# A change to a kernel

A Trainium2 kernel in raw Bass. Each change is traced through the code before it is run; then its result is given, and at the end why.

## The inputs

From the reference program:

~~~python
kernel_name = 'mk_xattn_seq_d4_seqx_r8_6295c4'
~~~

The reference program's inputs, by name, type and shape:

~~~text
x: float32 [4, 256, 512]
ctx_4096: float32 [4, 64, 512]
fside_BxSxS_0: float32 [4, 256, 256]
mask_BxS2_ik0: int32 [4, 64]
L0_xattn_lora_B: float32 [8, 512, 64]
L0_xattn_router_W: float32 [8, 512]
L0_xattn_router_b: float32 [8]
L1_xattn_Wq: float32 [512, 512]
L1_xattn_bq: float32 [512]
L1_xattn_Wk: float32 [512, 512]
L1_xattn_bk: float32 [512]
L1_xattn_Wv: float32 [512, 512]
L1_xattn_bv: float32 [512]
L1_xattn_Wo: float32 [512, 512]
L1_xattn_bo: float32 [512]
L1_xattn_ln_g: float32 [512]
L1_xattn_ln_b: float32 [512]
~~~

## The kernel

This version passes the check below. Parts that the changes do not touch are left out, as marked.

~~~python
from contextlib import ExitStack
import concourse.bass as bass
from concourse import mybir
ALU = mybir.AluOpType
ACT = mybir.ActivationFunctionType
F32 = mybir.dt.float32
F32R = mybir.dt.float32r
BF16 = mybir.dt.bfloat16
I32 = mybir.dt.int32
U32 = mybir.dt.uint32
AX_X = mybir.AxisListType.X
P = 128
B, S, H = 4, 256, 512
V = 64
NH, HD = 32, 16
NE, R = 8, 64
KC = H // P
ST = S // P
HC = P // HD
NBLK, LAYERS = 4, 2
TOPK = 8
SLOPE = 0.01
LORA_SCALE = 32.0 / R
QK_SCALE = HD ** -0.5
MASKED = -1e30
TAKEN = -2.0 ** 127
NAN_LIMIT = 1e4
LN_EPS = 1e-5
PART = 2 * HD
STACKED = 3 * PART + 4
SLOTS = 4
SLOT = 1024
def tile_order():
    order = [("square", 0, 0), ("distance", 0, 0), ("lora_a", 0, 0), ("router", 0, 0), ("distance", 0, 1),
             ("keys", 0, 0), ("mixed", 0, 0), ("update", 0, 0), ("values", 0, 0), ("query", 0, 0)]
    for b in range(B - 1):
        n = b + 1
        order += [("rows", b, 0), ("adjacency", b, 0), ("lora_a", n, 0), ("scores", b, 0), ("scores", b, 1),
                  ("square", n, 0), ("router", n, 0), ("scores", b, 2), ("scores", b, 3), ("distance", n, 0),
                  ("mixed", n, 0), ("shift", b, 0), ("update", n, 0), ("weights", b, 0), ("weights", b, 1)]
        order += [("output", b - 1, 0)] * (b > 0)
        order += [("weights", b, 2), ("distance", n, 1), ("attend", b, 0), ("weights", b, 3), ("query", n, 0),
                  ("attend", b, 1)]
    b = B - 1
    order += [("rows", b, 0), ("adjacency", b, 0)] + [("scores", b, i) for i in range(4)]
    order += [("wp", 0, 0), ("shift", b, 0), ("wp", 1, 0), ("spread", 0, 0), ("output", b - 1, 0),
              ("weights", b, 0), ("weights", b, 1), ("weights", b, 2), ("attend", b, 0), ("weights", b, 3),
              ("attend", b, 1), ("wp", 2, 0), ("spread", 1, 0), ("output", b, 0), ("spread", 2, 0),
              ("wp", 0, 1), ("wp", 3, 0), ("spread", 0, 1), ("wp", 1, 1), ("spread", 3, 0), ("wp", 2, 1),
              ("spread", 1, 1), ("wp", 3, 1), ("spread", 2, 1), ("spread", 3, 1)]
    return order
def xattn_graph_kernel(nc, xT, ctx, ctxT, mask, maskT, fsideT, lora_BT, router_WT, router_b,
                       WqT, bq_cols, WkT, bk_cols, WvT, bv, WoT, bo, ln_g, ln_b, out):
    order = tile_order()
# ... lines 55 to 59 left out
    with stack:
        front = ExitStack()
        def sb(name, shape, dt=F32, where=stack):
            return where.enter_context(nc.sbuf_tensor(name, shape, dt))
        def sem(name):
            return stack.enter_context(nc.semaphore(name))
        points = sb("points", [P, B, ST, H])
        adj = sb("adj", [P, B, KC, H], F32R)
        ident = sb("ident", [P, P])
        ident_wide = sb("ident_wide", [P, (2 * KC - 1) * P], BF16)
        ident_h = ident_wide[:, (KC - 1) * P:KC * P]
        def fb(name, shape, dt=F32):
            return sb(name, shape, dt, front)
        def under(*tensors):
            with ExitStack() as early:
                return [sb(name, shape, dt, early) for name, shape, dt in tensors]
# ... lines 76 to 94 left out
        wk, wv = under(("wk", [P, KC, H], F32), ("wv", [P, KC, H], F32))
        k_blk_hi = fb("k_blk_hi", [P, KC, HC, V], F32R)
        k_stack = fb("k_stack", [P, NH // 2, 2, V], F32R)
        sums, = under(("sums", [P, SLOT], F32))
        mixT_lo = fb("mixT_lo", [P, KC, S], F32R)
        loraB_raw, = under(("loraB_raw", [P, KC, H], F32))
        v_blk = fb("v_blk", [P, NH // 2, P])
        wq_raw, = under(("wq_raw", [P, KC, H], F32))
        q_stack = fb("q_stack", [P, NH // 2, S], F32R)
        ctx_t, bv_all = under(("ctx_t", [P, KC, B * V], F32), ("bv_all", [P, H], F32))
        attT = fb("attT", [P, KC, S])
        inv_sums = fb("inv_sums", [P, KC, S])
        sums_in = fb("sums_in", [V, V])
        inv_out = fb("inv_out", [V, V])
        shiftT = fb("shiftT", [2 * NH, S], F32R)
        shift = fb("shift", [P, ST, NH])
        lg = fb("lg", [P, ST, NE])
# ... lines 112 to 116 left out
        kT_hi = fb("kT_hi", [P, KC, B * V], F32R)
        kT_lo = adj[:, B - 1, :, 0:B * V]
        v_rows = fb("v_rows", [P, B // 2, H])
        k_full, k_part = under(("k_full", [P, KC, B * V], F32), ("k_part", [P, KC, B * V], F32))
        probT = fb("probT", [P, 2, 4 * S])
        half_neg = fb("half_neg", [V, V + 1])
        bo_all = fb("bo_all", [P, H])
        g_all = fb("g_all", [P, H])
# ... lines 125 to 156 left out
        psum = [stack.enter_context(nc.psum_tensor(f"slot{k}", [P, SLOT], F32)) for k in range(SLOTS)]
        loads = {}
        def load_sem(name):
            loads[name] = sem(f"load_{name}")
            return loads[name]
# ... lines 162 to 185 left out
        k_ready = sem("k_ready")
# ... lines 187 to 195 left out
        vblk_ready = sem("vblk_ready")
        row_ready = sem("row_ready")
        shift_ready = sem("shift_ready")
        shift_hi = sem("shift_hi")
        shift_lo = sem("shift_lo")
        prob_ready = sem("prob_ready")
        att_read = sem("att_read")
        sums_stored = sem("sums_stored")
        sums_loaded = sem("sums_loaded")
        inv_ready = sem("inv_ready")
        inv_stored = sem("inv_stored")
        inv_loaded = sem("inv_loaded")
        last_inv = sem("last_inv")
        att_ready = sem("att_ready")
        sq_ready = sem("sq_ready")
        raw_ready = sem("raw_ready")
# ... lines 212 to 221 left out
        vblk_consts = sem("vblk_consts")
# ... lines 223 to 240 left out
        def slot(key):
            return psum[use_of[key] % SLOTS]
        u_slot = [psum[(len(order) + k) % SLOTS] for k in (0, 1)]
        y_slot = [psum[(len(order) + k) % SLOTS] for k in (2, 3)]
        def wait_full(eng, *key):
            n = use_of[key]
            eng.wait_ge(slot_full[n % SLOTS], n // SLOTS + 1)
        read_by = {
# ... lines 249 to 252 left out
            "query": (q_ready, lambda b, i: KC * (b + 1)), "rows": (row_ready, lambda b, i: b + 1),
            "scores": (shift_ready, lambda b, i: 4 * b + i + 1), "shift": (shift_lo, lambda b, i: b + 1),
            "weights": (prob_ready, lambda b, i: KC * b + i + 1),
            "attend": (att_read, lambda b, i: 3 * (2 * b + i + 1)),
            "adjacency": (adj_ready, lambda b, i: b + 1), "output": (sum_ready, lambda b, i: ST * (b + 1)),
            "wp": (u_lo_ready, lambda b, i: wp_no[b, i] + 1),
            "spread": (points_ready, lambda b, i: spread_no[b, i] + 1),
        }
        def wait_read(eng, n):
            kind, b, i = order[n]
            done, count = read_by[kind]
            eng.wait_ge(done, count(b, i))
        def full(ins, *key):
            ins.then_inc(slot_full[use_of[key] % SLOTS], 1)
        def loaded(eng, name, count=1):
            eng.wait_ge(loads[name], 16 * count)
        def chain(eng, step):
            count = [0]
            def link(ins):
                count[0] += 1
                ins.then_inc(step, 1)
                eng.wait_ge(step, count[0])
            return link
        bounce = [nc.dram_tensor(f"{name}_bounce", (2 * B, 2, HC // 2, 2 * S), F32, kind="Internal").ap()
                  for name in ("sums", "inv")]
        k_bounce = [nc.dram_tensor(f"k_{part}_bounce", (KC, P, B, V), F32, kind="Internal").ap()
                    for part in ("hi", "lo")]
        def stack_keys(eng, b):
            for part, which in enumerate((0, 1, 0)):
                for a in range(2):
                    row = PART * part + HD * a
                    src = k_bounce[which].rearrange("c (j a d) b v -> b a d (c j) v", a=2, d=HD)[b, a]
                    eng.dma_start(k_stack[row:row + HD, :, a, :].bitcast(F32), src)\
                       .then_inc(next_k_stacked if b else k_stacked, 16)
        def stack_queries(eng, part, q):
            for j in range(HC // 2):
                eng.dma_start(q_stack[PART * part:PART * (part + 1), j::HC // 2, :].bitcast(F32),
                              q[PART * j:PART * (j + 1)].bitcast(F32))\
                   .then_inc(q_stacked, 16)
        block = stack.enter_context(nc.Block())
        @block.sync
        def _(sp):
            def load(dst, src, name):
                sp.dma_start(dst, src).then_inc(loads[name], 16)
            def chunks(w):
                return w.rearrange("(c p) n -> p c n", p=P)
            def load_x(b):
                load(x_in[:], xT.rearrange("(c p) (b s) -> b p c s", p=P, b=B)[b], f"x{b}")
            def load_xyz(b):
                load(xyz[0:V, :], ctx[b], f"xyz{b}")
                load(xyz_n[0:V, :], ctx[b], f"xyz{b}")
# ... lines 304 to 315 left out
            load(wo[:], chunks(WoT), "wo")
            load(g_all[:], ln_g.unsqueeze(0).broadcast_to([P, H]), "ln")
            load(b_all[:], ln_b.unsqueeze(0).broadcast_to([P, H]), "ln")
            def move_sums(b, i):
                k = 2 * b + i
                there, back = bounce[0][k], bounce[1][k]
                sp.wait_ge(att_read, 3 * k + 1)
                sp.dma_start(there.rearrange("g h (c s) -> h c g s", c=2),
                             sums[V:2 * V:HD].rearrange("h (c g s) -> h c g s", c=2, g=2)).then_inc(sums_stored, 16)
                sp.wait_ge(sums_stored, 16 * (k + 1))
                if k >= 1:
                    sp.wait_ge(inv_ready, k)
                sp.dma_start(sums_in[:], there.rearrange("g h (k n) -> (g h k) n", n=V)).then_inc(sums_loaded, 16)
                sp.wait_ge(inv_ready, k + 1)
                sp.dma_start(back.rearrange("g h (k n) -> (g h k) n", n=V), inv_out[:]).then_inc(inv_stored, 16)
                sp.wait_ge(inv_stored, 16 * (k + 1))
                if b >= 1:
                    sp.wait_ge(att_ready, b)
                sp.dma_start(inv_sums[:, 2 * i:2 * i + 2].rearrange("p c s -> p (c s)"),
                             back.rearrange("g h n -> (g h) n").unsqueeze(1).broadcast_to([HC, HD, 2 * S]))\
                    .then_inc(inv_loaded, 16)
            def stack_all_queries(b):
                if b >= 1:
                    wait_full(sp, "weights", b - 1, KC - 1)
                sp.wait_ge(q_hi_ready, b + 1)
                stack_queries(sp, 0, q_hi)
                stack_queries(sp, 1, q_hi)
                sp.wait_ge(q_lo_ready, b + 1)
                stack_queries(sp, 2, q_lo)
            for kind, b, i in order:
# ... lines 346 to 356 left out
                    sp.dma_start(q_stack[3 * PART:STACKED].bitcast(F32), shiftT[:].bitcast(F32))\
                        .then_inc(shift_stacked, 16)
                elif kind == "attend":
                    if i == 1 and b < B - 2:
                        stack_all_queries(b + 1)
                    if (b, i) != (B - 1, 1):
                        move_sums(b, i)
                    if i == 1 and b == B - 2:
                        stack_all_queries(b + 1)
                elif kind == "values":
                    for n, ready in enumerate((k_hi_ready, k_lo_ready)):
# ... lines 368 to 380 left out
        def _(pe):
            def mm(dst, lhsT, rhs, start, stop):
                return pe.matmul(dst, lhsT, rhs, start=start, stop=stop, skip_group_check=True)
            pe.wait_ge(consts, 2)
            def split_product(ps, w_hi, w_lo, y_hi, y_lo):
                for c in range(KC):
                    for step, (w, y) in enumerate(((w_hi, y_hi), (w_lo, y_hi), (w_hi, y_lo))):
                        for k in range(KC):
                            last = mm(ps[:, c * S:(c + 1) * S], w[:, k, c * P:(c + 1) * P], y[:, k, :],
                                      step == 0 and k == 0, step == 2 and k == KC - 1)
                return last
            def output(b, ps):
                pe.wait_ge(att_ready, b + 1)
                loaded(pe, "wo")
                for t in range(ST):
                    for k in range(KC):
                        last = mm(ps[:, t * H:(t + 1) * H], attT[:, k, t * P:(t + 1) * P], wo[:, k, :],
                                  k == 0, k == KC - 1)
                    if b == B - 1 and t == 0:
                        last.then_inc(half_output, 1)
                return last
            def wp(ps, n, b, blk):
                pe.wait_ge(p_hi_ready, n + 1)
                pe.wait_ge(p_lo_ready, n + 1)
                for m in range(KC):
                    dst = ps[:, m * S:(m + 1) * S]
                    for step, (pp, ww) in enumerate(((p_hi, fs_hi), (p_lo, fs_hi), (p_hi, fs_lo))):
                        for k in range(ST):
                            last = mm(dst, pp[:, b, k * H + m * P:k * H + (m + 1) * P], ww[:, blk, k, :],
                                      step == 0 and k == 0, step == 2 and k == ST - 1)
                return last
            def spread(ps, n, b, half):
                for uu, ready in ((u_hi, u_hi_ready), (u_lo, u_lo_ready)):
                    pe.wait_ge(ready, n + 1)
                    for o in range(ST):
                        for m in range(KC):
                            last = mm(ps[:, o * H:(o + 1) * H], uu[:, half, m, o * P:(o + 1) * P],
                                      adj[:, b, m, :], uu is u_hi and m == 0, uu is u_lo and m == KC - 1)
                return last
            for key in order:
# ... lines 421 to 491 left out
                elif kind == "weights":
                    pe.wait_ge(k_stack_ones, 1)
                    pe.wait_ge(k_stacked, 6 * 16)
                    if b >= 1:
                        pe.wait_ge(next_k_stacked, 6 * 16 * b)
                    pe.wait_ge(q_stacked, 3 * (HC // 2) * 16 * (b + 1))
                    pe.wait_ge(shift_stacked, 16 * (b + 1))
                    for j in range(4):
                        pair = 4 * i + j
                        last = mm(ps[:, j * S:(j + 1) * S],
                                  k_stack[0:STACKED, pair].rearrange("p h v -> p (h v)"), q_stack[0:STACKED, pair, :],
                                  True, True)
                elif kind == "attend":
                    pe.wait_ge(vblk_ready, 4 * (b + 1))
                    pe.wait_ge(vblk_consts, 4)
                    for cc in range(2):
                        c = 2 * i + cc
                        pe.wait_ge(prob_ready, 4 * b + c + 1)
                        for g in range(2):
                            for a in range(2):
                                j = 2 * g + a
                                last = mm(ps[:, (2 * cc + g) * S:(2 * cc + g + 1) * S], v_blk[:, 4 * c + j, :],
                                          probT[:, c % 2, j * S:(j + 1) * S], a == 0, a == 1)
                elif kind == "adjacency":
                    pe.wait_ge(near_ready, KC * (b + 1))
                    dst = ps[:].bitcast(BF16)
# ... lines 518 to 531 left out
                def free_y(n):
                    pe.wait_ge(points_ready, n - 1)
                def wp_batch(b):
                    wp(u_slot[b % 2], n + b, b, blk).then_inc(wp_done, 1)
                def spread_batch(b):
                    free_y(n + b)
                    spread(y_slot[b % 2], n + b, b, b % 2).then_inc(mix_done, 1)
# ... lines 539 to 553 left out
        def _(act):
            act.dma_start(bk_col[:], bk_cols).then_inc(loads["bk"], 16)
            act.dma_start(bq_col[:], bq_cols).then_inc(loads["bq"], 16)
            for half in range(2):
                act.dma_start(mask_col_i[half * V:(half + 1) * V, :], maskT)\
                   .then_inc(loads["mask_col"], 16)
            def flat(x, pattern="p c n -> p (c n)"):
                return x[:].rearrange(pattern)
            def split_p(n, b, half):
                act.wait_ge(p_full_ready, n + 1)
                act.activation(p_hi[:, b, :], p_full[:, half, :], ACT.Copy).then_inc(p_hi_ready, 1)
            def value_blocks(b):
                if b == 0:
                    act.wait_ge(vblk_consts, 4)
                    act.wait_ge(v_ready, 1)
                else:
                    wait_full(act, "attend", b - 1, 1)
                lo = (b % 2) * V
                src = v_rows[lo:lo + V, b // 2].rearrange("p (j a i d) -> p j a i d", a=2, i=2, d=HD)
                dst = v_blk[:].rearrange("p (j a) n -> p j a n", a=2)
                for a in range(2):
                    for half in range(2):
                        col = 32 * a + HD * half
                        act.activation(dst[half * V:(half + 1) * V, :, a, col:col + HD], src[:, :, a, half],
                                       ACT.Copy)\
                           .then_inc(vblk_ready, 1)
            def split_x1(b):
                if b >= 1:
                    wait_full(act, "query", b - 1, 0)
                act.wait_ge(x1_ready, b + 1)
                act.activation(flat(x1_hi), flat(x1), ACT.Copy).then_inc(x1_hi_ready, 1)
            def deviation(b):
                if b == 0:
                    act.wait_ge(dve_consts, 4)
                if b == B - 1:
                    act.activation(warm[:], eps[:], ACT.Sqrt)
                act.wait_ge(var_ready, ST * (b + 1))
                act.activation(dev[:], mean_var[:, :, 1], ACT.Sqrt, bias=eps[:]).then_inc(dev_ready, 1)
            def keep_u(ps, half):
                act.activation(u_hi[:, half].rearrange("p m o -> p (m o)"), ps[:], ACT.Copy)\
                   .then_inc(u_hi_ready, 1)
            def split_early_p(*keys):
                for b, i in keys:
                    n = wp_no[b, i]
                    split_p(n, b, n % 2)
            for key in order:
# ... lines 600 to 689 left out
                    split_p(first_looped, 0, 0)
                elif kind == "spread" and i == 1 and b >= 1:
                    split_p(first_looped + b, b, b % 2)
                elif kind == "attend":
                    if 2 * b + i >= 1:
                        act.wait_ge(sums_stored, 16 * (2 * b + i))
                    if i == 0:
                        wait_full(act, "update", min(b + 1, B - 1), 0)
                        if b >= 1:
                            wait_full(act, "output", b - 1, 0)
                    wait_full(act, *key)
                    act.activation(sums[V:2 * V, :], ps[V:2 * V, :], ACT.Copy).then_inc(att_read, 1)
                    for g in range(2):
                        act.activation(attT[g * V:(g + 1) * V, 2 * i:2 * i + 2, :],
                                       ps[0:V, :].rearrange("p (c g s) -> p c g s", c=2, g=2)[:, :, g], ACT.Copy)\
                           .then_inc(att_read, 1)
                elif kind == "adjacency":
                    wait_full(act, *key)
                    act.activation(adj[:, b].rearrange("p m n -> p (m n)"), ps[:].bitcast(BF16), ACT.Copy)\
                       .then_inc(adj_ready, 1)
            def blocks(n, last=False):
                def keep_next_u(b):
                    act.wait_ge(wp_done, n + b + 1 - first_looped)
                    keep_u(u_slot[b % 2], b % 2)
                keep_next_u(0)
                keep_next_u(1)
                for b in range(B):
                    if not last:
                        split_p(n + B + b, b, b % 2)
                    if b + 2 < B:
                        keep_next_u(b + 2)
# ... lines 721 to 724 left out
        def _(pool):
# ... lines 726 to 741 left out
            def key_blocks(b):
                if b >= 1:
                    wait_full(pool, "scores", b - 1, 3)
                for c in range(KC):
                    pool.tensor_tensor(k_blk_hi[:, c],
                                       kT_hi[:, c, b * V:(b + 1) * V].bitcast(F32).unsqueeze(1)
                                       .broadcast_to([P, HC, V]),
                                       diag[:].unsqueeze(2).broadcast_to([P, HC, V]), ALU.mult)\
                        .then_inc(kblk_ready, 1)
            def low_part(lo, full, hi, ready):
                pool.tensor_tensor(lo, full, hi.bitcast(F32), ALU.subtract).then_inc(ready, 1)
            def gain_and_offset(b):
                loaded(pool, "ln", 2)
                pool.wait_ge(normed, ST * (b + 1))
                pts = points[:, b]
                link(pool.tensor_tensor(pts, pts, g_all[:].unsqueeze(1).broadcast_to([P, ST, H]), ALU.mult))
                pool.tensor_tensor(pts, pts, b_all[:].unsqueeze(1).broadcast_to([P, ST, H]), ALU.add)\
                    .then_inc(ln_ready, 1)
            for key in order:
# ... lines 761 to 763 left out
                    low_part(loraB_lo[:], loraB_raw[:], loraB_hi[:], loraB_lo_ready)
                elif kind == "mixed" and b == 0:
                    pool.wait_ge(loraB_lo_ready, 1)
                    link(pool.memset(v_blk[:], 0.0))
                    ones_of = v_blk[:].rearrange("p (j a) n -> p j a n", a=2)
                    for a in range(2):
                        for half in range(2):
                            col = V + 32 * a + HD * half
                            pool.memset(ones_of[half * V:(half + 1) * V, :, a, col:col + HD], 1.0)\
                                .then_inc(vblk_consts, 1)
                            pool.wait_ge(vblk_consts, 2 * a + half + 1)
                elif kind == "values":
                    pool.wait_ge(wq_hi_ready, 1)
                    low_part(wq_lo[:], wq_raw[:], wq_hi[:], wq_lo_ready)
# ... lines 778 to 782 left out
                elif kind == "query":
                    pool.wait_ge(q_hi_ready, b + 1)
                    low_part(q_lo[:], q_full[:], q_hi[:], q_lo_ready)
                    if b >= 1:
                        wait_full(pool, "weights", b - 1, KC - 1)
                        stack_keys(pool, b)
                elif kind == "weights":
# ... lines 790 to 793 left out
            def split_p(n, b, half):
                pool.wait_ge(p_hi_ready, n + 1)
                low_part(p_lo[:, b, :], p_full[:, half, :], p_hi[:, b, :], p_lo_ready)
# ... lines 797 to 802 left out
        def _(dve):
# ... lines 804 to 815 left out
            def leaky(b, half):
                pts = points[:, b].rearrange("p c n -> p (c n)")
                dve.scalar_tensor_tensor(p_full[:, half, :], pts, SLOPE, pts, ALU.mult, ALU.max)\
                   .then_inc(p_full_ready, 1)
            def first_p(b):
                n = wp_no[b, 0]
                dve.wait_ge(ln_ready, b + 1)
                if n >= 2:
                    dve.wait_ge(p_lo_ready, n - 1)
                leaky(b, n % 2)
            def second_p(b):
                n = wp_no[b, 1]
                dve.wait_ge(points_ready, spread_no[b, 0] + 1)
                dve.wait_ge(p_lo_ready, n - 1)
                leaky(b, n % 2)
            def looped_p(b):
                dve.wait_ge(points_ready, spread_no[b, 1] + 1)
                dve.wait_ge(p_lo_ready, first_looped + b - 1)
                leaky(b, b % 2)
            def nearest(b, i):
                for j in range(2):
                    n = 2 * i + j
                    tile = slot(("distance", b, i))[:, j * H:(j + 1) * H]
                    if j == 0:
                        wait_full(dve, "distance", b, i)
                        if i == 0 and b >= 1:
                            wait_full(dve, "adjacency", b - 1, 0)
                    link(dve.max(top8[:, j], tile))
                    link(dve.match_replace(near_of[:, n], top8[:, j], tile, TAKEN))
                    own = ident_wide[:, (KC - 1 - n) * P:(2 * KC - 1 - n) * P]
                    dve.scalar_tensor_tensor(near_of[:, n], near_of[:, n], TAKEN, own, ALU.is_equal, ALU.add)\
                       .then_inc(near_ready, 1)
            def invert(b, i):
                k = 2 * b + i
                dve.wait_ge(sums_loaded, 16 * (k + 1))
                if k >= 1:
                    dve.wait_ge(inv_stored, 16 * k)
                dve.reciprocal(inv_out[:], sums_in[:]).then_inc(inv_ready, 1)
            def divide(b):
                dve.wait_ge(att_read, 6 * (b + 1))
                dve.wait_ge(inv_loaded, 32 * (b + 1) - 16 * (b == B - 1))
                dve.tensor_tensor(attT[:], attT[:], inv_sums[:], ALU.mult).then_inc(att_ready, 1)
            def add_rows(b, ps):
                dve.wait_ge(row_ready, b + 1)
                for t in range(ST):
                    if b == B - 1 and t == 0:
                        dve.wait_ge(half_output, 1)
                    else:
                        wait_full(dve, "output", b, 0)
                    pts = points[:, b, t]
                    dve.tensor_tensor(pts, pts, ps[:, t * H:(t + 1) * H], ALU.add).then_inc(sum_ready, 1)
                    dve.wait_ge(sum_ready, ST * b + t + 1)
                    link(dve.bn_stats(stats[:, t], pts))
                    dve.bn_aggr(mean_var[:, t], stats[:, t]).then_inc(var_ready, 1)
            def normalize(b):
                pts = points[:, b]
                dve.wait_ge(dev_ready, b + 1)
                link(dve.reciprocal(rstd[:], dev[:]))
                for t in range(ST):
                    dve.tensor_scalar(pts[:, t], pts[:, t], mean_var[:, t, 0:1], rstd[:, t:t + 1],
                                      ALU.subtract, ALU.mult).then_inc(normed, 1)
            def keep_u(ps, n, half):
                dve.wait_ge(u_hi_ready, n + 1)
                dve.tensor_tensor(u_lo[:, half].rearrange("p m o -> p (m o)"), ps[:],
                                  u_hi[:, half].rearrange("p m o -> p (m o)").bitcast(F32), ALU.subtract)\
                   .then_inc(u_lo_ready, 1)
            def update_points(ps, b):
                pts = points[:, b].rearrange("p c n -> p (c n)")
                dve.scalar_tensor_tensor(pts, ps[:], 1.0 / (TOPK + 1), pts, ALU.mult, ALU.add)\
                   .then_inc(points_ready, 1)
            def center(b):
                loaded(dve, "ln", 2)
                dve.wait_ge(var_ready, ST * (b + 1))
                for t in range(ST):
                    dve.scalar_tensor_tensor(points[:, b, t], points[:, b, t], mean_var[:, t, 0:1], g_all[:],
                                             ALU.subtract, ALU.mult).then_inc(normed, 1)
            def scale(b):
                dve.wait_ge(dev_ready, b + 1)
                link(dve.reciprocal(rstd[:], dev[:]))
                dve.wait_ge(normed, ST * (b + 1))
                if b == B - 2:
                    dve.wait_ge(ln_ready, b)
                for t in range(ST):
                    last = dve.scalar_tensor_tensor(points[:, b, t], points[:, b, t], rstd[:, t:t + 1], b_all[:],
                                                    ALU.mult, ALU.add)
                last.then_inc(ln_ready, 1)
            def split_first_p(b):
                n = wp_no[b, 0]
                dve.wait_ge(p_hi_ready, n + 1)
                dve.tensor_tensor(p_lo[:, b, :], p_full[:, n % 2, :], p_hi[:, b, :].bitcast(F32), ALU.subtract)\
                   .then_inc(p_lo_ready, 1)
# ... lines 907 to 924 left out
            for key in order:
# ... lines 926 to 941 left out
                    def per_row(x):
                        return x.unsqueeze(2).broadcast_to([P, ST, NE])
# ... lines 944 to 957 left out
                    nearest(b, i)
                elif kind == "mixed":
                    dve.wait_ge(mixT_ready, b + 1)
                    if b >= 2:
                        dve.wait_ge(sums_stored, 32 * (b - 1))
                    dve.tensor_tensor(mixT_lo[:].rearrange("p c s -> p (c s)"), ps[:],
                                      mixT_hi[:].rearrange("p c s -> p (c s)").bitcast(F32), ALU.subtract)\
                       .then_inc(mixT_lo_ready, 1)
                elif kind == "update":
# ... lines 967 to 973 left out
                    if b >= 1:
                        wait_full(dve, "rows", b - 1, 0)
                        dve.wait_ge(x1_lo_ready, b)
                    y = x1[:].rearrange("p c s -> p (c s)")
# ... lines 978 to 1002 left out
                elif kind == "scores":
                    if (b, i) == (B - 1, 0):
                        wait_full(dve, "adjacency", B - 1, 0)
                        first_p(0)
                    if i == 0 and b >= 1:
                        wait_full(dve, "shift", b - 1, 0)
                    wait_full(dve, *key)
                    pairs = shift[:, i // 2].rearrange("p (a j) -> p j a", a=2)[:, HC * (i % 2):HC * (i % 2 + 1)]
                    dve.tensor_reduce(pairs, ps[:].rearrange("p (j a v) -> p j a v", a=2, v=V),
                                      AX_X, ALU.max, negate=True).then_inc(shift_ready, 1)
                elif kind == "shift":
                    dve.wait_ge(shift_hi, b + 1)
                    dve.tensor_tensor(shiftT[NH:2 * NH, :], ps[0:NH, 0:S], shiftT[0:NH, :].bitcast(F32),
                                      ALU.subtract).then_inc(shift_lo, 1)
                    if b + 1 < B:
                        if b >= 1:
                            invert(b - 1, 1)
                        nearest(b + 1, 0)
                        if b >= 1:
                            divide(b - 1)
                elif key == ("attend", B - 1, 1):
                    invert(b, 0)
                    dve.wait_ge(att_ready, B - 1)
                    dve.wait_ge(att_read, 3 * (2 * b + i) + 1)
                    for g in range(2):
                        dve.reciprocal(inv_sums[g * V:(g + 1) * V, 2 * i:2 * i + 2, :],
                                       sums[V:2 * V, :].rearrange("p (c g s) -> p c g s", c=2, g=2)[:, :, g])\
                           .then_inc(last_inv, 1)
                    dve.wait_ge(last_inv, 2)
                    divide(b)
                elif kind == "attend" and i == 1:
                    invert(b, 0)
                elif kind == "output":
                    add_rows(b, ps)
                    if b >= B - 2:
# ... lines 1038 to 1046 left out
                    if key == ("wp", 3, 0):
                        second_p(2)
                elif kind == "spread":
                    if key == ("spread", 0, 0):
                        divide(B - 2)
                    wait_full(dve, *key)
                    update_points(ps, b)
                    if key == ("spread", 1, 0):
# ... lines 1055 to 1074 left out
                    first_p(1)
                if key == ("scores", B - 1, 3):
                    split_first_p(1)
                    invert(b - 1, 1)
            def blocks(n, last=False):
                def keep_next_u(b):
                    keep_u(u_slot[b % 2], n + b, b % 2)
                keep_next_u(0)
                keep_next_u(1)
                for b in range(B):
                    dve.wait_ge(mix_done, n + b + 1 - first_looped)
                    update_points(y_slot[b % 2], b)
                    if not last:
                        dve.wait_ge(points_ready, n + b + 1)
                        dve.wait_ge(p_lo_ready, n + B + b - 1)
                        leaky(b, b % 2)
                    if b + 2 < B:
                        keep_next_u(b + 2)
# ... lines 1093 to 1095 left out
def kernel(**inputs):
# ... lines 1097 to 1119 left out
    args = [nc.dram_tensor(f"in_{k}", v.shape, mybir.dt.from_np(v.dtype), kind="ExternalInput").ap()
            for k, v in arrays.items()]
    out = nc.dram_tensor("out_points", (B, S, H), F32, kind="ExternalOutput").ap()
# ... lines 1123 to 1126 left out
~~~

## The check

Each version is built for the chip and then run in the instruction-level simulator with its race detector on. The run must end, and the outputs must be finite and agree with the reference within bounds. A version can fail by a data race, a semaphore race, a deadlock, NaN or inf, wrong values, a read of memory that it has not written, or a refusal by the build. The simulator fills memory that was never written with NaN and refuses most reads of bytes that still belong to an earlier tile.

## Change 1, to the kernel above

~~~diff
--- before.py
+++ after.py
@@ -35,17 +35,19 @@
              ("keys", 0, 0), ("mixed", 0, 0), ("update", 0, 0), ("values", 0, 0), ("query", 0, 0)]
     for b in range(B - 1):
         n = b + 1
-        order += [("rows", b, 0), ("adjacency", b, 0), ("lora_a", n, 0), ("scores", b, 0), ("scores", b, 1),
-                  ("square", n, 0), ("router", n, 0), ("scores", b, 2), ("scores", b, 3), ("distance", n, 0),
-                  ("mixed", n, 0), ("shift", b, 0), ("update", n, 0), ("weights", b, 0), ("weights", b, 1)]
+        order += [("rows", b, 0), ("adjacency", b, 0)]
+        order += [("turn", b - 1, 0)] * (b > 0)
+        order += [("lora_a", n, 0), ("scores", b, 0), ("scores", b, 1), ("square", n, 0), ("router", n, 0)]
         order += [("output", b - 1, 0)] * (b > 0)
-        order += [("weights", b, 2), ("distance", n, 1), ("attend", b, 0), ("weights", b, 3), ("query", n, 0),
-                  ("attend", b, 1)]
+        order += [("scores", b, 2), ("scores", b, 3), ("distance", n, 0), ("mixed", n, 0), ("shift", b, 0),
+                  ("update", n, 0), ("weights", b, 0), ("weights", b, 1), ("weights", b, 2), ("distance", n, 1),
+                  ("attend", b, 0), ("weights", b, 3), ("query", n, 0), ("attend", b, 1)]
     b = B - 1
-    order += [("rows", b, 0), ("adjacency", b, 0)] + [("scores", b, i) for i in range(4)]
-    order += [("wp", 0, 0), ("shift", b, 0), ("wp", 1, 0), ("spread", 0, 0), ("output", b - 1, 0),
-              ("weights", b, 0), ("weights", b, 1), ("weights", b, 2), ("attend", b, 0), ("weights", b, 3),
-              ("attend", b, 1), ("wp", 2, 0), ("spread", 1, 0), ("output", b, 0), ("spread", 2, 0),
+    order += [("rows", b, 0), ("adjacency", b, 0), ("turn", b - 1, 0), ("scores", b, 0), ("scores", b, 1),
+              ("output", b - 1, 0), ("scores", b, 2), ("scores", b, 3), ("wp", 0, 0), ("shift", b, 0),
+              ("wp", 1, 0), ("spread", 0, 0), ("weights", b, 0), ("weights", b, 1), ("weights", b, 2),
+              ("attend", b, 0), ("weights", b, 3), ("attend", b, 1), ("wp", 2, 0), ("turn", b, 0),
+              ("spread", 1, 0), ("output", b, 0), ("spread", 2, 0),
               ("wp", 0, 1), ("wp", 3, 0), ("spread", 0, 1), ("wp", 1, 1), ("spread", 3, 0), ("wp", 2, 1),
               ("spread", 1, 1), ("wp", 3, 1), ("spread", 2, 1), ("spread", 3, 1)]
     return order
@@ -95,17 +97,16 @@
         wk, wv = under(("wk", [P, KC, H], F32), ("wv", [P, KC, H], F32))
         k_blk_hi = fb("k_blk_hi", [P, KC, HC, V], F32R)
         k_stack = fb("k_stack", [P, NH // 2, 2, V], F32R)
-        sums, = under(("sums", [P, SLOT], F32))
         mixT_lo = fb("mixT_lo", [P, KC, S], F32R)
         loraB_raw, = under(("loraB_raw", [P, KC, H], F32))
-        v_blk = fb("v_blk", [P, NH // 2, P])
+        probT = fb("probT", [P, 2, 4 * S])
         wq_raw, = under(("wq_raw", [P, KC, H], F32))
         q_stack = fb("q_stack", [P, NH // 2, S], F32R)
         ctx_t, bv_all = under(("ctx_t", [P, KC, B * V], F32), ("bv_all", [P, H], F32))
         attT = fb("attT", [P, KC, S])
-        inv_sums = fb("inv_sums", [P, KC, S])
-        sums_in = fb("sums_in", [V, V])
-        inv_out = fb("inv_out", [V, V])
+        att_rows = fb("att_rows", [P, ST, H])
+        inv_sums = fb("inv_sums", [P, ST, NH // 2])
+        v_ones = fb("v_ones", [P, NH // 2, 2, HD + 1])
         shiftT = fb("shiftT", [2 * NH, S], F32R)
         shift = fb("shift", [P, ST, NH])
         lg = fb("lg", [P, ST, NE])
@@ -118,7 +119,6 @@
         kT_lo = adj[:, B - 1, :, 0:B * V]
         v_rows = fb("v_rows", [P, B // 2, H])
         k_full, k_part = under(("k_full", [P, KC, B * V], F32), ("k_part", [P, KC, B * V], F32))
-        probT = fb("probT", [P, 2, 4 * S])
         half_neg = fb("half_neg", [V, V + 1])
         bo_all = fb("bo_all", [P, H])
         g_all = fb("g_all", [P, H])
@@ -199,13 +199,7 @@
         shift_hi = sem("shift_hi")
         shift_lo = sem("shift_lo")
         prob_ready = sem("prob_ready")
-        att_read = sem("att_read")
-        sums_stored = sem("sums_stored")
-        sums_loaded = sem("sums_loaded")
-        inv_ready = sem("inv_ready")
-        inv_stored = sem("inv_stored")
-        inv_loaded = sem("inv_loaded")
-        last_inv = sem("last_inv")
+        rows_normed = sem("rows_normed")
         att_ready = sem("att_ready")
         sq_ready = sem("sq_ready")
         raw_ready = sem("raw_ready")
@@ -253,7 +247,7 @@
             "query": (q_ready, lambda b, i: KC * (b + 1)), "rows": (row_ready, lambda b, i: b + 1),
             "scores": (shift_ready, lambda b, i: 4 * b + i + 1), "shift": (shift_lo, lambda b, i: b + 1),
             "weights": (prob_ready, lambda b, i: KC * b + i + 1),
-            "attend": (att_read, lambda b, i: 3 * (2 * b + i + 1)),
+            "attend": (rows_normed, lambda b, i: 2 * b + i + 1), "turn": (att_ready, lambda b, i: b + 1),
             "adjacency": (adj_ready, lambda b, i: b + 1), "output": (sum_ready, lambda b, i: ST * (b + 1)),
             "wp": (u_lo_ready, lambda b, i: wp_no[b, i] + 1),
             "spread": (points_ready, lambda b, i: spread_no[b, i] + 1),
@@ -273,8 +267,6 @@
                 ins.then_inc(step, 1)
                 eng.wait_ge(step, count[0])
             return link
-        bounce = [nc.dram_tensor(f"{name}_bounce", (2 * B, 2, HC // 2, 2 * S), F32, kind="Internal").ap()
-                  for name in ("sums", "inv")]
         k_bounce = [nc.dram_tensor(f"k_{part}_bounce", (KC, P, B, V), F32, kind="Internal").ap()
                     for part in ("hi", "lo")]
         def stack_keys(eng, b):
@@ -316,24 +308,6 @@
             load(wo[:], chunks(WoT), "wo")
             load(g_all[:], ln_g.unsqueeze(0).broadcast_to([P, H]), "ln")
             load(b_all[:], ln_b.unsqueeze(0).broadcast_to([P, H]), "ln")
-            def move_sums(b, i):
-                k = 2 * b + i
-                there, back = bounce[0][k], bounce[1][k]
-                sp.wait_ge(att_read, 3 * k + 1)
-                sp.dma_start(there.rearrange("g h (c s) -> h c g s", c=2),
-                             sums[V:2 * V:HD].rearrange("h (c g s) -> h c g s", c=2, g=2)).then_inc(sums_stored, 16)
-                sp.wait_ge(sums_stored, 16 * (k + 1))
-                if k >= 1:
-                    sp.wait_ge(inv_ready, k)
-                sp.dma_start(sums_in[:], there.rearrange("g h (k n) -> (g h k) n", n=V)).then_inc(sums_loaded, 16)
-                sp.wait_ge(inv_ready, k + 1)
-                sp.dma_start(back.rearrange("g h (k n) -> (g h k) n", n=V), inv_out[:]).then_inc(inv_stored, 16)
-                sp.wait_ge(inv_stored, 16 * (k + 1))
-                if b >= 1:
-                    sp.wait_ge(att_ready, b)
-                sp.dma_start(inv_sums[:, 2 * i:2 * i + 2].rearrange("p c s -> p (c s)"),
-                             back.rearrange("g h n -> (g h) n").unsqueeze(1).broadcast_to([HC, HD, 2 * S]))\
-                    .then_inc(inv_loaded, 16)
             def stack_all_queries(b):
                 if b >= 1:
                     wait_full(sp, "weights", b - 1, KC - 1)
@@ -357,11 +331,7 @@
                     sp.dma_start(q_stack[3 * PART:STACKED].bitcast(F32), shiftT[:].bitcast(F32))\
                         .then_inc(shift_stacked, 16)
                 elif kind == "attend":
-                    if i == 1 and b < B - 2:
-                        stack_all_queries(b + 1)
-                    if (b, i) != (B - 1, 1):
-                        move_sums(b, i)
-                    if i == 1 and b == B - 2:
+                    if i == 1 and b < B - 1:
                         stack_all_queries(b + 1)
                 elif kind == "values":
                     for n, ready in enumerate((k_hi_ready, k_lo_ready)):
@@ -502,16 +472,23 @@
                                   k_stack[0:STACKED, pair].rearrange("p h v -> p (h v)"), q_stack[0:STACKED, pair, :],
                                   True, True)
                 elif kind == "attend":
-                    pe.wait_ge(vblk_ready, 4 * (b + 1))
-                    pe.wait_ge(vblk_consts, 4)
+                    pe.wait_ge(vblk_ready, 2 * (b + 1))
+                    pe.wait_ge(vblk_consts, 2)
                     for cc in range(2):
                         c = 2 * i + cc
                         pe.wait_ge(prob_ready, 4 * b + c + 1)
-                        for g in range(2):
-                            for a in range(2):
-                                j = 2 * g + a
-                                last = mm(ps[:, (2 * cc + g) * S:(2 * cc + g + 1) * S], v_blk[:, 4 * c + j, :],
-                                          probT[:, c % 2, j * S:(j + 1) * S], a == 0, a == 1)
+                        for t in range(ST):
+                            for j in range(4):
+                                col = t * H + (4 * cc + j) * 2 * (HD + 1)
+                                last = mm(ps[:, col:col + 2 * (HD + 1)],
+                                          probT[:, c % 2, j * S + t * P:j * S + (t + 1) * P],
+                                          v_ones[:, 4 * c + j].rearrange("p a n -> p (a n)"), True, True)
+                elif kind == "turn":
+                    pe.wait_ge(rows_normed, 2 * (b + 1))
+                    for c in range(KC):
+                        for t in range(ST):
+                            last = pe.transpose(ps[:, c * S + t * P:c * S + (t + 1) * P],
+                                                att_rows[:, t, c * P:(c + 1) * P], ident[:])
                 elif kind == "adjacency":
                     pe.wait_ge(near_ready, KC * (b + 1))
                     dst = ps[:].bitcast(BF16)
@@ -564,19 +541,15 @@
                 act.activation(p_hi[:, b, :], p_full[:, half, :], ACT.Copy).then_inc(p_hi_ready, 1)
             def value_blocks(b):
                 if b == 0:
-                    act.wait_ge(vblk_consts, 4)
+                    act.wait_ge(vblk_consts, 2)
                     act.wait_ge(v_ready, 1)
                 else:
                     wait_full(act, "attend", b - 1, 1)
                 lo = (b % 2) * V
-                src = v_rows[lo:lo + V, b // 2].rearrange("p (j a i d) -> p j a i d", a=2, i=2, d=HD)
-                dst = v_blk[:].rearrange("p (j a) n -> p j a n", a=2)
+                src = v_rows[lo:lo + V, b // 2].rearrange("p (j a d) -> p j a d", a=2, d=HD)
                 for a in range(2):
-                    for half in range(2):
-                        col = 32 * a + HD * half
-                        act.activation(dst[half * V:(half + 1) * V, :, a, col:col + HD], src[:, :, a, half],
-                                       ACT.Copy)\
-                           .then_inc(vblk_ready, 1)
+                    act.activation(v_ones[a * V:(a + 1) * V, :, a, 0:HD], src[:, :, a], ACT.Copy)\
+                       .then_inc(vblk_ready, 1)
             def split_x1(b):
                 if b >= 1:
                     wait_full(act, "query", b - 1, 0)
@@ -690,19 +663,11 @@
                     split_p(first_looped, 0, 0)
                 elif kind == "spread" and i == 1 and b >= 1:
                     split_p(first_looped + b, b, b % 2)
-                elif kind == "attend":
-                    if 2 * b + i >= 1:
-                        act.wait_ge(sums_stored, 16 * (2 * b + i))
-                    if i == 0:
-                        wait_full(act, "update", min(b + 1, B - 1), 0)
-                        if b >= 1:
-                            wait_full(act, "output", b - 1, 0)
+                elif kind == "turn":
+                    if b >= 1:
+                        wait_full(act, "output", b - 1, 0)
                     wait_full(act, *key)
-                    act.activation(sums[V:2 * V, :], ps[V:2 * V, :], ACT.Copy).then_inc(att_read, 1)
-                    for g in range(2):
-                        act.activation(attT[g * V:(g + 1) * V, 2 * i:2 * i + 2, :],
-                                       ps[0:V, :].rearrange("p (c g s) -> p c g s", c=2, g=2)[:, :, g], ACT.Copy)\
-                           .then_inc(att_read, 1)
+                    act.activation(flat(attT), ps[:], ACT.Copy).then_inc(att_ready, 1)
                 elif kind == "adjacency":
                     wait_full(act, *key)
                     act.activation(adj[:, b].rearrange("p m n -> p (m n)"), ps[:].bitcast(BF16), ACT.Copy)\
@@ -764,14 +729,10 @@
                     low_part(loraB_lo[:], loraB_raw[:], loraB_hi[:], loraB_lo_ready)
                 elif kind == "mixed" and b == 0:
                     pool.wait_ge(loraB_lo_ready, 1)
-                    link(pool.memset(v_blk[:], 0.0))
-                    ones_of = v_blk[:].rearrange("p (j a) n -> p j a n", a=2)
+                    link(pool.memset(v_ones[:], 0.0))
                     for a in range(2):
-                        for half in range(2):
-                            col = V + 32 * a + HD * half
-                            pool.memset(ones_of[half * V:(half + 1) * V, :, a, col:col + HD], 1.0)\
-                                .then_inc(vblk_consts, 1)
-                            pool.wait_ge(vblk_consts, 2 * a + half + 1)
+                        pool.memset(v_ones[a * V:(a + 1) * V, :, a, HD:HD + 1], 1.0).then_inc(vblk_consts, 1)
+                        pool.wait_ge(vblk_consts, a + 1)
                 elif kind == "values":
                     pool.wait_ge(wq_hi_ready, 1)
                     low_part(wq_lo[:], wq_raw[:], wq_hi[:], wq_lo_ready)
@@ -845,16 +806,18 @@
                     own = ident_wide[:, (KC - 1 - n) * P:(2 * KC - 1 - n) * P]
                     dve.scalar_tensor_tensor(near_of[:, n], near_of[:, n], TAKEN, own, ALU.is_equal, ALU.add)\
                        .then_inc(near_ready, 1)
-            def invert(b, i):
-                k = 2 * b + i
-                dve.wait_ge(sums_loaded, 16 * (k + 1))
-                if k >= 1:
-                    dve.wait_ge(inv_stored, 16 * k)
-                dve.reciprocal(inv_out[:], sums_in[:]).then_inc(inv_ready, 1)
-            def divide(b):
-                dve.wait_ge(att_read, 6 * (b + 1))
-                dve.wait_ge(inv_loaded, 32 * (b + 1) - 16 * (b == B - 1))
-                dve.tensor_tensor(attT[:], attT[:], inv_sums[:], ALU.mult).then_inc(att_ready, 1)
+            def normalize_rows(b, i, ps):
+                if b >= 1:
+                    wait_full(dve, "turn", b - 1, 0)
+                wait_full(dve, "attend", b, i)
+                sums_of = ps[:].rearrange("p (t n) -> p t n", t=ST)[:, :, 0:NH // 2 * (HD + 1)]\
+                    .rearrange("p t (h e) -> p t h e", e=HD + 1)
+                link(dve.reciprocal(inv_sums[:], sums_of[:, :, :, HD]))
+                for t in range(ST):
+                    dst = att_rows[:, t, i * (H // 2):(i + 1) * (H // 2)].rearrange("p (h d) -> p h d", d=HD)
+                    last = dve.tensor_tensor(dst, sums_of[:, t, :, 0:HD],
+                                             inv_sums[:, t].unsqueeze(2).broadcast_to([P, NH // 2, HD]), ALU.mult)
+                last.then_inc(rows_normed, 1)
             def add_rows(b, ps):
                 dve.wait_ge(row_ready, b + 1)
                 for t in range(ST):
@@ -958,8 +921,6 @@
                     nearest(b, i)
                 elif kind == "mixed":
                     dve.wait_ge(mixT_ready, b + 1)
-                    if b >= 2:
-                        dve.wait_ge(sums_stored, 32 * (b - 1))
                     dve.tensor_tensor(mixT_lo[:].rearrange("p c s -> p (c s)"), ps[:],
                                       mixT_hi[:].rearrange("p c s -> p (c s)").bitcast(F32), ALU.subtract)\
                        .then_inc(mixT_lo_ready, 1)
@@ -1015,23 +976,9 @@
                     dve.tensor_tensor(shiftT[NH:2 * NH, :], ps[0:NH, 0:S], shiftT[0:NH, :].bitcast(F32),
                                       ALU.subtract).then_inc(shift_lo, 1)
                     if b + 1 < B:
-                        if b >= 1:
-                            invert(b - 1, 1)
                         nearest(b + 1, 0)
-                        if b >= 1:
-                            divide(b - 1)
-                elif key == ("attend", B - 1, 1):
-                    invert(b, 0)
-                    dve.wait_ge(att_ready, B - 1)
-                    dve.wait_ge(att_read, 3 * (2 * b + i) + 1)
-                    for g in range(2):
-                        dve.reciprocal(inv_sums[g * V:(g + 1) * V, 2 * i:2 * i + 2, :],
-                                       sums[V:2 * V, :].rearrange("p (c g s) -> p c g s", c=2, g=2)[:, :, g])\
-                           .then_inc(last_inv, 1)
-                    dve.wait_ge(last_inv, 2)
-                    divide(b)
-                elif kind == "attend" and i == 1:
-                    invert(b, 0)
+                elif kind == "attend":
+                    normalize_rows(b, i, ps)
                 elif kind == "output":
                     add_rows(b, ps)
                     if b >= B - 2:
@@ -1047,8 +994,6 @@
                     if key == ("wp", 3, 0):
                         second_p(2)
                 elif kind == "spread":
-                    if key == ("spread", 0, 0):
-                        divide(B - 2)
                     wait_full(dve, *key)
                     update_points(ps, b)
                     if key == ("spread", 1, 0):
@@ -1075,7 +1020,6 @@
                     first_p(1)
                 if key == ("scores", B - 1, 3):
                     split_first_p(1)
-                    invert(b - 1, 1)
             def blocks(n, last=False):
                 def keep_next_u(b):
                     keep_u(u_slot[b % 2], n + b, b % 2)
~~~

### Trace

1. Hunks in order.
- `tile_order`: adds `("turn", b, 0)`, moves `output` ahead of the later `scores`.
- Allocations: drops `sums`, `v_blk`, `sums_in`, `inv_out`. `probT` moves to follow `loraB_raw`. Adds `att_rows` [P,2,512] and `v_ones` [P,16,2,17], shrinks `inv_sums` to [P,2,16]. The old `probT` line after `k_full, k_part` goes.
- Semaphores: drops `att_read`, the sums and inv families and `last_inv`; adds `rows_normed`; `att_ready` now counts ACT's turn copies.
- `read_by`: new entries for attend and turn.
- SP: `move_sums` and the bounce tensors go.
- PE: attend is now probT-stationary with 34 columns; a transpose fills the turn slot.
- ACT: `value_blocks` gives 2 increments per batch; turn copies to `attT`.
- Pool: `v_ones` constants, `vblk_consts` to 2.
- DVE: `normalize_rows` replaces `invert` and `divide`; the mixed wait on `sums_stored` goes.

2. Slot rotation: do the added kinds shift the final slots? Four turns are added (b = 0, 1, 2 through the moved lines and b = 3 in the tail), and the number of outputs stays four. So `len(order) % SLOTS` is unchanged, and `u_slot`, `y_slot` keep their places. `use_of` is rebuilt from the order.

3. Attend columns: `col = t*H + (4*cc+j)*34`. For t=0, cc=0, j=0 it is 0..33; for t=1, cc=1, j=3 it is 750..783. Bank 0 holds columns 0..511 and bank 1 holds 512..1023, so no matmul crosses a bank. Each is start and stop on disjoint columns, with no open group that a bit clear could harm. The read view takes 16*17 = 272 columns per t, split as 16 heads of 17, with the sum in column 16. `v_ones` flattened as (a n) gives 17 per head, so the indices agree.

4. `v_ones` contents: Pool zeroes 544 elements, and `link` waits. Ones go to partitions 0..63 for a=0 and 64..127 for a=1, column 16. ACT writes columns 0..15 after `vblk_consts` 2. `src` with `(j a d)` takes 16 pairs by 2 by 16 = 512. PE waits 2(b+1). Later batches wait for attend (b-1,1) full, so PE has finished reading. This closes.

5. DVE `normalize_rows`: each `tensor_tensor` has one PSUM input and one SBUF input, legal for VectorE. The reciprocal is linked before its use. `rows_normed` rises once per (b,i), 2 per batch; PE's turn waits 2(b+1). `att_rows` is overwritten for b>=1 only after turn (b-1) is full. Turn (b-1) precedes attend (b,0) in the order, so no cycle forms here.

6. `attT`: ACT writes it at turn b after output (b-1) is full. Output (b-1) stands before turn b everywhere, also in the tail. PE output waits `att_ready` b+1, one increment per turn, and ACT makes that increment. This closes.

7. The removed waits: attend on ACT waited for `update` because `sums` lay over `mixT_lo`. With `sums` gone the mixed wait on `sums_stored` has no object.

8. Overlays. `under` closes its ExitStack, so the next `fb` begins at the same bytes.
- `loraB_raw` is 4*512*4 = 8192 bytes; `probT` is 2*1024*4 = 8192 bytes. Pool's read of `loraB_raw` ends before `loraB_lo_ready`, long before the first weights tile reaches `probT`.
- `wq_raw` 8192 bytes lies within `q_stack` 16384, as before.
- `ctx_t` 4096 + `bv_all` 2048 lie over `attT` 4096 + the first half of `att_rows`. Attend needs the values computed from them, so the first write comes later.

9. Overlay of `k_full, k_part`: 4*256*4 = 4096 each, 8192 bytes in all. Before, the following allocation was `probT` of 8192 bytes, which covered exactly that region. What follows now? `half_neg` [64,65] is 260 bytes, then `bo_all` 2048, then `g_all` 2048, then tensors of left-out lines. Offsets are about 0..260, 260..2308 and 2308..4356, allowing for padding. So `k_full` at 0..4096 covers `half_neg` on partitions 0..63, all of `bo_all` and most of `g_all`; `k_part` covers the tail of `g_all` and whatever follows.

10. Are these later-lived or early-written? `g_all` is loaded by SP, `load(g_all[:], ln_g...)`, with the other initial loads ahead of the `for kind, b, i in order` loop on SP. It is used at every layer norm (`gain_and_offset`, `center`), far after keys. The printed lines beside it have no wait on any key semaphore. `k_full` and `k_part` are key intermediates, and the stage they feed is stored by SP at the "values" step, in that later loop. Their writers need the keys tile in PSUM, and no printed line makes them wait on `loads["ln"]`. The lines 304 to 315 and the key evacuation are left out, so a hidden wait cannot be excluded. The diff adds none to either side, and the old layout had no need of one.

11. Which symptom? The Trainium skill's DMA page says that data is known to have landed only at the completion semaphore, so SP's queue position does not order the DMA against an engine's write. The `g_all` load and the key-stage writes therefore hit the same SBUF bytes with nothing shown to order them. The same holds for `bo_all` wherever its load is issued. If `half_neg` is a set-up constant, as its name suggests, key data would replace it before `("square", 1, 0)`.

12. Weighing: the PE, ACT, Pool and DVE rewiring closes on counts and shapes. The moved `probT` leaves the 8 KiB overlay of `k_full, k_part` on top of persistent parameters whose DMA loads have no printed order with the key writes. The unordered overlap is met at start-up, ahead of any comparison of values. The forecast is a data race, with wrong values as second choice.

Verdict before the run: it fails with a data race (chance of passing: 9 in 100).

### Result

The version failed with a data race.

~~~text
RaceCondition: Single-core race (core 0)
WRITE(k_full) without proper synchronization with prior op WRITE(bo_all) that updates load_bo to 16, but this WRITE only waited on load_bo >= 0. The prior op is SDMA packets on HWDGE queue of SP (qSPDynamicHW) engines 0,1,2,3,4,5,6,7,8,9,10,11,12,13,14,15 (#12 on engine 0).
Prior Instruction I-64 :  SP DMACopy out=[dt.float32@bo_all_set:[[512, 128], [1, 512]]] in=[dt.float32@in_bo_set:[[0, 128], [1, 512]]] queue=qSPDynamicHW mode=Copy oob_is_err=True cce_op=AluOpType.bypass single_packet=False ant_dge_precooked=True  update:S[load_bo]+=16
Current Instruction I-2204 : ACT Activation wait:S[slot_full1]>=2 out=[dt.float32@k_full_set:[[1024, 128], [1, 256]]] in=[dt.float32@slot1_set:[[1024, 128], [1, 256]], dt.float32@bk_col_set:[[4, 128], [1, 1]], 1, 0] func=ActivationFunctionType.Identity  update:S[k_ready]++1
~~~

## Trying a fix

Steps 9 to 11 found it: with `probT` moved, `k_full` lies over `bo_all`. The message names Activation I-2204 writing `k_full` while having waited only for `load_bo` >= 0, against DMA I-64 raising it to 16. Both temporaries need a region that stays unused until the keys are stored.

~~~diff
--- before.py
+++ after.py
@@ -101,5 +101,6 @@
         loraB_raw, = under(("loraB_raw", [P, KC, H], F32))
         probT = fb("probT", [P, 2, 4 * S])
-        wq_raw, = under(("wq_raw", [P, KC, H], F32))
+        wq_raw, k_full, k_part = under(("wq_raw", [P, KC, H], F32), ("k_full", [P, KC, B * V], F32),
+                                       ("k_part", [P, KC, B * V], F32))
         q_stack = fb("q_stack", [P, NH // 2, S], F32R)
         ctx_t, bv_all = under(("ctx_t", [P, KC, B * V], F32), ("bv_all", [P, H], F32))
@@ -119,5 +120,4 @@
         kT_lo = adj[:, B - 1, :, 0:B * V]
         v_rows = fb("v_rows", [P, B // 2, H])
-        k_full, k_part = under(("k_full", [P, KC, B * V], F32), ("k_part", [P, KC, B * V], F32))
         half_neg = fb("half_neg", [V, V + 1])
         bo_all = fb("bo_all", [P, H])
~~~

`wq_raw` takes 8192 bytes and the two key temporaries 4096 each, exactly the 16384 of `q_stack`, so no persistent parameter is covered and no space is added. SP waits for the key parts at "values" and stacks queries later, which likely orders the last temporary reads before the first `q_stack` write. The remaining risk is a left-out reader, or another overlay in the unprinted allocations that the shifted layout disturbs. Chance of passing: 77 in 100.

The patched version failed with a data race.

~~~text
RaceCondition: Single-core race (core 0)
WRITE(inv_sums) without proper synchronization with prior op READ(inv_sums) which is DVE instruction #86, but this WRITE is only synchronized with DVE instructions through #85.
Prior Instruction I-2794 : DVE TensorTensor wait:S[dve_step]>=44 out=[dt.float32@att_rows_set:[[1024, 128], [1, 256]]] in=[dt.float32@slot3_set:[[1024, 128], [17, 16], [1, 16]], dt.float32@inv_sums_set:[[32, 128], [1, 16], [0, 16]]] op=AluOpType.mult 
Current Instruction I-2797 : DVE Reciprocal wait:S[slot_full2]>=8 out=[dt.float32@inv_sums_set:[[32, 128], [1, 32]]] in=[dt.float32@slot2_set+16:[[1024, 128], [512, 2], [17, 16]]]  update:S[dve_step]++1
~~~

### A second try, on top of the first

The first fault is gone: no message about `k_full` remains, and the run now reaches `normalize_rows`, where change 1 left another one. In (0,0), `link` orders the reciprocal before the two multiplies. The t=0 multiply, I-2794, is DVE instruction #86 and raises nothing; the t=1 multiply raises `rows_normed`. The next call, (0,1), waits for its attend slot (`slot_full2` >= 8), and its Reciprocal I-2797 rewrites `inv_sums`, synchronized only through #85. Nothing makes DVE wait for its own multiplies, and queue order alone does not satisfy the detector. With one `inv_sums` for all calls, a repair must order every reciprocal after both multiplies of the preceding call. That call has index 2b+i-1, so its last multiply brings `rows_normed` to 2b+i. A wait for 2b+i before the reciprocal supplies this, also across batches, where the wait for turn b-1 reaches DVE only through PE.

~~~diff
--- before.py
+++ after.py
@@ -810,4 +810,6 @@
                 if b >= 1:
                     wait_full(dve, "turn", b - 1, 0)
+                if 2 * b + i >= 1:
+                    dve.wait_ge(rows_normed, 2 * b + i)
                 wait_full(dve, "attend", b, i)
                 sums_of = ps[:].rearrange("p (t n) -> p t n", t=ST)[:, :, 0:NH // 2 * (HD + 1)]\
~~~

The count is right: each call raises `rows_normed` once, so 2b+i is reached when the preceding call's last multiply completes, and t=0 precedes it in the same queue. The wait is on work already issued, so it cannot deadlock. Shared bytes are unchanged. The risk is a third fault later in the run, in the tail or the left-out tensors, whose offsets change 1 shifted and whose former waits it removed. Chance of passing: 66 in 100.

The patched version passed the check.

Both reported races are gone and the run ends clean; the patched version was not run on a chip. The patches cure the faults: the key temporaries leave the parameters' bytes, and DVE waits for its own products. For i = 0 with b ≥ 1 the new wait adds nothing, since turn b-1 already follows `rows_normed` 2b. The order before `q_stack`'s first write rested partly on left-out lines. Nothing of the change is given up.

## Why change 1 failed

The rule comes from the message and the Trainium skill's DMA page: only the full completion count shows that a load has landed. Before the change `probT` protected these bytes: it covered both key temporaries and is filled only from weights tiles, long after keys.

The second rule is the detector's: an engine may rewrite bytes only after a wait, direct or through another engine, that covers their last readers, on the same engine too, where an explicit drain also serves. At b ≥ 1, i = 0 the turn supplied that; at i = 1 no printed line did, and the message shows the gap for (0, 1). The run does not show whether a chip would compute wrong values there.

A chip would be harmed by the overlay too (not run). Even if every load lands first, `k_full` and `k_part` together replace all of `bo_all` and `g_all`; the latter is what `center` and `gain_and_offset` read later. A wait on the loads would therefore not help.

The trace in hindsight. Right cause. Steps 9 to 11 decided it.

Step 2 is false in "b = 0, 1, 2 through the moved lines and b = 3 in the tail": the loop emits turns 0 and 1, the tail turns 2 and 3. The total of four stands.

Steps 5 and 12 overlooked `inv_sums`, so "rewiring closes" was too strong. The first try's run shows that race once the overlay is mended; its forecast named other risks. The second try's wait is the difference between that failing run and the passing patched version.

Steps 10 and 11 rested on left-out lines for the key evacuation and the `bo_all` load. The message settles both: ACT writes `k_full` with no wait on `load_bo`. It names `bo_all`, where step 10 worked from `g_all`; the `g_all` conflict stays likely. The `half_neg` remark in step 11 was a guess and stays open; the patched version moves the key tensors off those bytes.

To carry over. When a change moves or removes an allocation that follows a scoped, already closed one, add up in bytes which tensors now inherit that space. Check that waits order every use of each against those of the scoped tensor, and that neither replaces a value that is still to be read; a parameter loaded at start-up and read to the end fails this. For a scratch tensor reused by successive calls, look also for the wait that covers the previous call's last reads.
